# A change to a kernel

A Trainium2 kernel in Tile. Each change is traced through the code before it is run; then its result is given, and at the end why.

## The inputs

From the reference program:

~~~python
kernel_name = 'mk_sandwich_d2_jaxref_r8_c09c84'
~~~

The reference program's inputs, by name, type and shape:

~~~text
L0_attn_x: float32 [16, 512, 128]
L0_attn_w_qkv: float32 [3072, 128]
L0_attn_w_out: float32 [128, 1024]
L0_ffn_centroids: float32 [8, 128]
L0_ffn_ln_g: float32 [128]
L0_ffn_ln_b: float32 [128]
L0_ffn_w1: float32 [8, 128, 512]
L0_ffn_b1: float32 [8, 512]
L0_ffn_w2: float32 [8, 512, 128]
L0_ffn_b2: float32 [8, 128]
L1_attn_Wqkv: float32 [128, 384]
L1_attn_bqkv: float32 [384]
L1_attn_Wout: float32 [128, 128]
L1_attn_bout: float32 [128]
L1_ffn_W1: float32 [128, 512]
L1_ffn_b1: float32 [512]
L1_ffn_quantum_phases: float32 [512]
L1_ffn_quantum_weights_real: float32 [512]
L1_ffn_quantum_weights_imag: float32 [512]
L1_ffn_W2: float32 [512, 128]
L1_ffn_b2: float32 [128]
~~~

## The kernel

This version passes the check below. Parts that the changes do not touch are left out, as marked.

~~~python
import math
from contextlib import ExitStack
import numpy as np
import concourse.bass as bass
import concourse.tile as tile
from concourse import mybir
from concourse._compat import with_exitstack
from concourse.masks import make_identity
F32 = mybir.dt.float32
I32 = mybir.dt.int32
F32R = mybir.dt.float32r
BF16 = mybir.dt.bfloat16
AF = mybir.ActivationFunctionType
ALU = mybir.AluOpType
AX = mybir.AxisListType
PSUM = bass.MemoryType.PSUM
AFTER = mybir.DependencyInfo(mybir.DependencyClass.Sync, mybir.DependencyReason.DATA)
DRAM = bass.MemoryType.DRAM
P = 128
B, T, C = 16, 512, 128
NTB = T // P
NT = B * NTB
LN_EPS = 1e-5
RMS_EPS = 1e-6
H0, D0, WIN = 16, 64, 32
QT = 64
KW = QT + WIN
NEG = -1e30
# ... lines 29 to 37 stand in the diff
TWO_PI = 2.0 * math.pi
INV_2PI = 1.0 / TWO_PI
ROUND = 12582912.0
PI_A = 6.28125
PI_B = TWO_PI - PI_A
PI_IN = 3.1415925
TURN = 6.283185
def constants():
    t = np.arange(T, dtype=np.float32)
    def angles(d):
        inv = (1.0 / np.float32(10000.0) ** (np.arange(0, d, 2, dtype=np.float32) / np.float32(d))).astype(np.float32)
        return np.outer(t, inv).astype(np.float32).T
    a = angles(D0)
    rope0 = np.tile(np.stack([np.cos(a), np.sin(a)], 1), (4, 1, 1))
    a = angles(D1)
    rope1 = np.stack([np.cos(a), np.sin(a)], 1)
    rope1 = np.tile(np.repeat(rope1, H1 // 4, 0), (8, 1, 1))
    q, k = np.arange(QT)[:, None], np.arange(KW)[None, :]
    inside = (k >= q) & (k <= q + WIN)
    mask = np.stack([inside & (k + QT * i >= WIN) for i in range(T // QT)], 1)
    mask = np.where(mask, 0.0, NEG).reshape(QT, NTB, 2, KW).transpose(0, 2, 1, 3)
# ... lines 59 to 72 stand in the diff
        self.tc, self.nc, self.a = tc, tc.nc, a
        self.keep = ctx.enter_context(tc.tile_pool(name="keep", bufs=1))
        self.small = ctx.enter_context(tc.tile_pool(name="small", bufs=3))
    def const(self, shape, name, dtype=F32):
        return self.keep.tile(shape, dtype, name=name, tag=name)
def per_token(ap, n=P):
    return ap.unsqueeze(2).to_broadcast([ap.shape[0], ap.shape[1], n])
def stats(net, x4, name):
    nc, k = net.nc, x4.shape[1]
    st = net.small.tile([P, k, 6], F32, name=f"st_{name}", tag="st")
# ... lines 83 to 87 left out
def coeffs(net, mv, mul, add, name, r=None, nm=None):
    nc, k = net.nc, mv.shape[1]
    v = net.small.tile([P, k], F32, name=f"v_{name}", tag="cv")
    if r is None:
        r = net.small.tile([P, k], F32, name=f"r_{name}", tag="cr")
        nm = net.small.tile([P, k], F32, name=f"nm_{name}", tag="cnm")
    nc.vector.tensor_scalar(v, mv[:, :, 1], mul, add, op0=ALU.mult, op1=ALU.add)
    nc.gpsimd.tensor_tensor(r, v, net.mhalf[:, 0:1].to_broadcast([P, k]), ALU.pow)
    nc.vector.scalar_tensor_tensor(nm, mv[:, :, 0], -1.0, r, op0=ALU.mult, op1=ALU.mult)
    return r, nm
def scaled(net, out4, x4, r, nm):
    for j in range(x4.shape[1]):
        net.nc.vector.tensor_scalar(
            out4[:, j, :], x4[:, j, :], r[:, j : j + 1], nm[:, j : j + 1], op0=ALU.mult, op1=ALU.add
        )
def normed(net, pool, x4, name, mul=1.0, add=LN_EPS):
    r, nm = coeffs(net, stats(net, x4, name), mul, add, name)
    z = pool.tile([P, x4.shape[1], C], F32, name=f"z_{name}", tag="z")
# ... lines 106 to 110 left out
def normed_in(net, x4, name, out, scale=None, mul=1.0, add=LN_EPS):
# ... lines 112 to 120 left out
    nc.vector.tensor_scalar(v, mv[:, :, 1], mul, add, op0=ALU.mult, op1=ALU.add)
    r = net.small.tile([P, k], F32, name=f"r_{name}", tag="cr")
    nc.gpsimd.tensor_tensor(r, v, net.mhalf[:, 0:1].to_broadcast([P, k]), ALU.pow)
    yield 2
    nm = net.small.tile([P, k], F32, name=f"nm_{name}", tag="cnm")
    nc.vector.scalar_tensor_tensor(nm, mv[:, :, 0], -1.0, r, op0=ALU.mult, op1=ALU.mult)
    for j in range(k):
        if scale:
            scale(out[:, j, :], x4[:, j, :], r[:, j : j + 1], nm[:, j : j + 1])
        else:
            nc.gpsimd.tensor_scalar(
                out[:, j, :], x4[:, j, :], r[:, j : j + 1], nm[:, j : j + 1], op0=ALU.mult, op1=ALU.add
            )
def run_due(tasks, now):
    for task in list(tasks):
        if task[0] <= now:
            lag = next(task[1], None)
            if lag is None:
                tasks.remove(task)
            else:
                task[0] = now + lag
def transposed(net, psum, z4, name, tag):
    ps = psum.tile([P, T], F32, name=f"tp_{name}", tag=tag)
    for j in range(z4.shape[1]):
        net.nc.tensor.transpose(ps[:, j * P : (j + 1) * P], z4[:, j, :], net.ident)
    return ps
def setup(net):
    nc, a = net.nc, net.a
    net.x = []
    for b in range(B):
        xb = net.const([P, NTB, C], f"x{b}")
        net.x.append(xb)
    net.load_x = lambda b: nc.sync.dma_start(out=net.x[b], in_=a["L0_attn_x"][b].rearrange("(j p) d -> p j d", p=P))
    net.load_x(0)
    net.ident = net.const([P, P], "ident")
    make_identity(nc, net.ident)
    net.mhalf = net.const([P, 1], "mhalf")
    nc.gpsimd.memset(net.mhalf, -0.5)
    net.ones = net.const([P, P], "ones")
    nc.gpsimd.memset(net.ones, 1.0)
    net.zr = net.const([P, B, NTB], "zr")
# ... lines 162 to 168 stand in the diff
    at = 0
    net.col_at = {}
    for key, n in (
        ("L0_ffn_b1", E * FC), ("L1_ffn_b1", FC), ("L1_ffn_quantum_phases", FC),
        ("L1_ffn_quantum_weights_real", FC), ("L1_ffn_quantum_weights_imag", FC),
        ("L0_ffn_ln_g", 1), ("L0_ffn_ln_b", 1), ("L0_ffn_centroids", E),
    ):
        src = a[key]
        if key == "L0_ffn_b1":
# ... lines 178 to 180 left out
        nc.scalar.dma_start(out=rows[at : at + n, :], in_=src)
        net.col_at[key] = (at, n)
        at += n
    net.cols = net.const([P, P], "pcol")
    with net.tc.tile_pool(name="ps_setup", bufs=1, space=PSUM) as ps:
        pt = ps.tile([P, P], F32, name="pt_cols")
        nc.tensor.transpose(pt, rows, net.ident)
        nc.vector.tensor_copy(net.cols, pt)
    def col(key):
        i, n = net.col_at[key]
        return net.cols[:, i : i + n]
    net.col = col
def windowed_attention(net):
    nc, tc, a = net.nc, net.tc, net.a
    NU, NP, NC = 2 * B, H0 // 4, H0 * D0 // P
    HALF = D0 // 2
    with ExitStack() as ctx:
        wp = ctx.enter_context(tc.tile_pool(name="w0", bufs=1))
        rope = wp.tile([P, 2, T], F32, name="rope0")
        nc.scalar.dma_start(out=rope, in_=a["c_rope0"])
        mask = wp.tile([P, 2, NTB, KW], BF16, name="mask0")
        eye = wp.tile([P, P], BF16, name="eye0")
        nc.vector.tensor_copy(eye, net.ident)
        wqk = wp.tile([P, 2, NG, 2, P], F32, name="wqk")
        wv = wp.tile([P, H0 * D0], F32, name="wv")
        wo = wp.tile([P, NC, C], F32, name="wo0")
        with tc.tile_pool(name="wload", bufs=1) as lp, tc.tile_pool(name="ps_w", bufs=2, space=PSUM) as ps:
# ... lines 208 to 210 left out
            raw = lp.tile([P, 2 * NG, 2, C], F32, name="raw_qk")
# ... lines 212 to 220 left out
            for g in range(NG):
                pt = ps.tile([P, 2, 2, P], F32, name=f"pw_{g}", tag="pw")
# ... lines 223 to 226 left out
            for g in range(NC // 4):
                pt = ps.tile([P, 4, P], F32, name=f"pwv_{g}", tag="pw")
# ... lines 229 to 231 left out
            for g in range(NC // 4):
                pt = ps.tile([P, 4, P], F32, name=f"pwo_{g}", tag="pw")
# ... lines 234 to 245 left out
        tok = ctx.enter_context(tc.tile_pool(name="tok0", bufs=2))
        rp = ctx.enter_context(tc.tile_pool(name="turn0", bufs=2))
        up = ctx.enter_context(tc.tile_pool(name="unit0", bufs=2))
        sp = ctx.enter_context(tc.tile_pool(name="s0", bufs=3))
        dp = ctx.enter_context(tc.tile_pool(name="far0", bufs=3, space=DRAM))
        ps_s = ctx.enter_context(tc.tile_pool(name="ps0_s", bufs=1, space=PSUM))
        ps_q = ctx.enter_context(tc.tile_pool(name="ps0_q", bufs=1, space=PSUM))
        ps_x = ctx.enter_context(tc.tile_pool(name="ps0_x", bufs=3, space=PSUM))
        ps_o = ctx.enter_context(tc.tile_pool(name="ps0_o", bufs=1, space=PSUM))
        xnT, ao, oT, pairs, tasks = {}, {}, {}, {}, []
        def by_scalar(out, x, r, nm):
            nc.scalar.activation(out, x, AF.Identity, bias=nm, scale=r)
        def prepare(b):
# ... lines 259 to 261 left out
            pz = transposed(net, ps_x, z, f"a{b}", "x")
# ... lines 263 to 266 left out
        def project(u, kind, g):
            b, half = divmod(u, 2)
            n = f"{u}_{kind}_{g}"
            ps = ps_q.tile([P, 2, T], F32, name=f"pq_{n}", tag="q")
# ... lines 271 to 278 left out
            far = dp.tile([2, 2, 2, HALF, T], F32, name=f"far_{n}", tag="far")
# ... lines 280 to 283 left out
            at = kind * WIN
# ... lines 285 to 288 left out
        def values(u, j):
            b, half = divmod(u, 2)
            pv = ps_x.tile([P, T], F32, name=f"pv_{u}_{j}", tag="x")
            nc.tensor.matmul(
                pv, lhsT=xnT[b][:, WIN + j * P : WIN + (j + 1) * P], rhs=wv[:, half * T : (half + 1) * T],
                start=True, stop=True,
            )
            nc.scalar.copy(v_odd[u % 2][:, j, :], pv)
            if j == NTB - 1:
                odd, even = v_odd[u % 2], v_even[u % 2]
                nc.sync.dma_start(out=even[:64, 1:, :], in_=odd[64:, : NTB - 1, :])
                nc.sync.dma_start(out=even[64 : 64 + WIN, :, :], in_=odd[:WIN, :, :])
                nc.sync.dma_start(out=even[WIN:64, 0, :], in_=odd[P - WIN :, NTB - 1, :])
        def score(n):
# ... lines 303 to 305 left out
            for c in range(2):
                for r in range(2):
                    at = slice(64 * r, 64 * r + 64)
# ... lines 309 to 312 left out
            for j in range(NTB):
                for c in range(2):
                    t = j * P + c * 64
                    for r in range(2):
                        at = slice(64 * r, 64 * r + 64)
# ... lines 318 to 339 left out
        def turn(n):
            pr = pairs[n]
            prT = sp.tile([P, 2, 2, NTB, QT], F32, name=f"prT_{n}", tag="prT")
            pt = [ps_x.tile([P, 2, NTB, QT], F32, name=f"pt_{n}_{c}", tag="x") for c in range(2)]
            for r in range(2):
                for j in range(NTB):
                    for c in range(2):
                        at = slice(QT * c, QT * c + QT)
# ... lines 348 to 351 left out
        def products(n):
            u, p = divmod(n, NP)
            prT = pairs.pop(n)
            if p == 0:
                oT[u] = up.tile([P, NP, T], F32, name=f"oT_{u}", tag="oT")
            po = ps_o.tile([P, T], F32, name=f"po_{n}", tag="o")
            for j in range(NTB):
                for c in range(2):
                    v = (v_even, v_odd)[c][u % 2]
                    t = j * P + c * 64
                    for r in range(2):
                        at = (2 * p + r) * D0
                        nc.tensor.matmul(
                            po[D0 * r : D0 * r + D0, t : t + 64], lhsT=v[:KW, j, at : at + D0],
                            rhs=prT[:KW, c, r, j, :], start=True, stop=True,
                        )
            nc.vector.tensor_copy(oT[u][:, p, :], po)
        def project_out(u, part):
            b, half = divmod(u, 2)
            pf = ps_x.tile([P, 2, C], F32, name=f"pf_{u}_{part}", tag="x")
            o = oT[u]
            for i in range(2):
                j = 2 * part + i
# ... lines 375 to 379 left out
            if half == 0 and part == 0:
                ao[b] = tok.tile([P, NTB, C], F32, name=f"ao_{b}", tag="ao")
            to = ao[b][:, 2 * part : 2 * part + 2, :]
            if half == 0:
                nc.scalar.copy(to, pf)
            else:
                nc.vector.tensor_tensor(to, to, pf, ALU.add)
        def close(b):
            xb, o = net.x[b], ao.pop(b)
            yield 1
            yield from normed_in(net, o, f"ao{b}", o)
            nc.gpsimd.tensor_tensor(xb, xb, o, ALU.add)
            yield 1
            mv = stats(net, xb, f"e{b}")
            yield 1
            coeffs(net, mv, 1.0, LN_EPS, f"y{b}", net.yr[:, b, :], net.ynm[:, b, :])
            coeffs(net, mv, 1.0 + LN_EPS, LN_EPS * LN_EPS, f"ez{b}", net.zr[:, b, :], net.znm[:, b, :])
            yield 1
# ... lines 398 to 403 stand in the diff
            nc.scalar.activation(
# ... lines 405 to 418 stand in the diff
            for n in range(-NP - 2, NP * (NU + 2) + 16):
                u, p = divmod(n, NP)
                if 0 <= n - 1 < NP * NU:
                    weigh(n - 1)
                if 0 <= n < NP * NU:
                    score(n)
                ahead, k = divmod(n + NP + 2, NP)
                if ahead < NU:
                    kind, g = ((1, 0), (0, 0), (1, 1), (0, 1))[k]
                    task = project(ahead, kind, g)
                    tasks.append([n + next(task), task])
                if 0 <= u + 1 < NU and p >= 2:
                    values(u + 1, p - 1)
                if p == 0 and 0 <= u - 2 < NU:
                    project_out(u - 2, 1)
                    if u % 2:
                        tasks.append([n, close((u - 2) // 2)])
                if 0 <= n - 2 < NP * NU:
                    products(n - 2)
                if 0 <= n - 1 < NP * NU:
                    turn(n - 1)
                if 0 <= u + 1 < NU and p % 2:
                    values(u + 1, p // 2 * 3)
                if p == 2 and 0 <= u - 1 < NU:
                    project_out(u - 1, 0)
                if p == 0 and u % 2 and (u + 3) // 2 < B:
# ... lines 445 to 605 stand in the diff
    KR = 6 * D1
    with ExitStack() as ctx:
        wp = ctx.enter_context(tc.tile_pool(name="w1", bufs=1))
        raw = wp.tile([P, 3, H1, D1], F32, name="raw1")
        nc.sync.dma_start(out=raw, in_=a["L1_attn_Wqkv"].rearrange("c (s h d) -> c s h d", s=3, h=H1))
        rope = wp.tile([P, 2, T], F32, name="rope1")
        nc.scalar.dma_start(out=rope, in_=a["c_rope1"])
        w = wp.tile([P, 2, 2, 2, 2, HD, HQ], F32, name="wqk1")
        for half in range(2):
            for kind in range(2):
                of = raw[:, kind, :, half * HD : half * HD + HD].rearrange("c (z s r) d -> c r z d s", z=2, r=2)
                for r in range(2):
                    for z in range(2):
                        nc.vector.tensor_copy(w[:, half, kind, r, z], of[:, r, z])
        bias = wp.tile([P, 2], F32, name="bias1")
        bq = a["L1_attn_bqkv"].rearrange("(k z s r d o) -> k r z d s o", k=3, z=2, s=HQ, r=2, o=1)
        for half in range(2):
            for kind in range(2):
                for r in range(2):
                    for z in range(2):
                        at = ((kind * 2 + r) * 2 + z) * HD * HQ
                        nc.scalar.dma_start(
                            out=bias[at : at + HD * HQ, half : half + 1],
                            in_=bq[kind, r, z, half * HD : half * HD + HD],
                        )
        vbias = wp.tile([P, 1, H1 * D1], F32, name="vbias")
        nc.sync.dma_start(
            out=vbias[:, 0, :], in_=a["L1_attn_bqkv"].rearrange("(o n) -> o n", o=1)[:, 2 * C :].to_broadcast([P, C])
        )
        wo = wp.tile([P, C], F32, name="wo1")
        nc.sync.dma_start(out=wo, in_=a["L1_attn_Wout"])
        bout = wp.tile([P, 1, C], F32, name="bout")
        nc.sync.dma_start(
            out=bout[:, 0, :], in_=a["L1_attn_bout"].rearrange("(o c) -> o c", o=1).to_broadcast([P, C])
        )
        ones_row = net.ones[: H1, :]
        qs = [wp.tile([P, HQ, T], F32R, name=f"qs{i}") for i in range(5)]
        ks = [wp.tile([P, HQ, T], F32R, name=f"ks{i}") for i in range(5)]
# ... lines 644 to 656 left out
        dp = ctx.enter_context(tc.tile_pool(name="far1", bufs=2, space=DRAM))
        tok = ctx.enter_context(tc.tile_pool(name="tok1", bufs=2))
        rp = ctx.enter_context(tc.tile_pool(name="rope1p", bufs=1))
        op = ctx.enter_context(tc.tile_pool(name="out1", bufs=1))
        up = ctx.enter_context(tc.tile_pool(name="unit1", bufs=2))
        ep = ctx.enter_context(tc.tile_pool(name="e1", bufs=12))
        ps_s = ctx.enter_context(tc.tile_pool(name="ps1_s", bufs=2, space=PSUM))
        ps_e = ctx.enter_context(tc.tile_pool(name="ps1_e", bufs=3, space=PSUM))
        ps_o = ctx.enter_context(tc.tile_pool(name="ps1_o", bufs=1, space=PSUM))
# ... lines 666 to 669 left out
        def arrive(b):
            xb = net.x[b]
            hb = tok.tile([P, NTB, C], F32, name=f"hb_{b}", tag="fo")
            for j in range(NTB):
                n = b * NTB + j
                nc.gpsimd.indirect_dma_start(
                    out=hb[:, j, :], out_offset=None, in_=net.back,
                    in_offset=bass.IndirectOffsetOnAxis(ap=net.slots[:, n : n + 1], axis=0),
# ... lines 678 to 689 left out
        def project(b):
# ... lines 691 to 693 left out
            pz = two_banks(f"tp_f{b}")[:, 0, :]
# ... lines 695 to 700 left out
            ps = two_banks(f"pqk_{b}")
# ... lines 702 to 800 left out
                e = ep.tile([P, T], F32, name=f"ex_{b}_{k}_{r}", tag="ex")
# ... lines 802 to 821 left out
            sc = op.tile([P, T * H1 // P], F32, name=f"sc_{b}", tag="sc")
# ... lines 823 to 829 left out
            far = dp.tile([H1, 1, T], F32, name=f"far_{b}", tag="far")
# ... lines 831 to 844 left out
        heaps, nms, outs, weights, tasks = {}, {}, [], [], []
# ... lines 846 to 869 left out
def sine_ffn(net, out):
    nc, tc, a = net.nc, net.tc, net.a
    with ExitStack() as ctx:
        wp = ctx.enter_context(tc.tile_pool(name="w2", bufs=1))
        w1 = wp.tile([P, FF], F32, name="w1f")
        nc.sync.dma_start(out=w1, in_=a["L1_ffn_W1"])
        w2 = wp.tile([P, FC, C], F32, name="w2f")
        nc.sync.dma_start(out=w2, in_=a["L1_ffn_W2"].rearrange("(f p) d -> p f d", p=P))
        b2 = wp.tile([P, C], F32, name="b2f")
        nc.sync.dma_start(out=b2, in_=a["L1_ffn_b2"].rearrange("(o c) -> o c", o=1).to_broadcast([P, C]))
        b1, theta = net.col("L1_ffn_b1"), net.col("L1_ffn_quantum_phases")
        wr, wi = net.col("L1_ffn_quantum_weights_real"), net.col("L1_ffn_quantum_weights_imag")
        def column(name):
            return wp.tile([P, FC], F32, name=name)
# ... lines 884 to 905 left out
        nc.vector.scalar_tensor_tensor(base, b1, 0.1, r, op0=ALU.mult, op1=ALU.add)
        nc.vector.tensor_scalar(base, base, INV_2PI, None, op0=ALU.mult)
        tok = ctx.enter_context(tc.tile_pool(name="tok2", bufs=3))
        hp = ctx.enter_context(tc.tile_pool(name="hidden2", bufs=2))
        up = ctx.enter_context(tc.tile_pool(name="unit2", bufs=5))
        ps_t = ctx.enter_context(tc.tile_pool(name="ps2_t", bufs=1, space=PSUM))
        ps_h = ctx.enter_context(tc.tile_pool(name="ps2_h", bufs=5, space=PSUM))
        ps_o = ctx.enter_context(tc.tile_pool(name="ps2_o", bufs=2, space=PSUM))
# ... lines 914 to 916 left out
        def enter(b):
# ... lines 918 to 920 left out
            pz = transposed(net, ps_t, z, f"g{b}", "t")
            zTs[b] = tok.tile([P, T], F32, name=f"zT2_{b}", tag="zT")
            nc.scalar.copy(zTs[b], pz)
        def hidden(b, f):
            u = f"{b}_{f}"
            if f == 0:
                hTs[b] = hp.tile([P, FC, T], F32, name=f"hT2_{b}", tag="hT")
            ph = ps_h.tile([P, T], F32, name=f"ph2_{u}", tag="h")
            nc.tensor.matmul(ph, lhsT=w1[:, f * P : (f + 1) * P], rhs=zTs[b], start=True, stop=True)
            turns = up.tile([P, T], F32, name=f"turns_{u}", tag="turns")
            nc.scalar.activation(turns, ph, AF.Identity, bias=base[:, f : f + 1], scale=0.1 * INV_2PI)
            yield 1
            whole = up.tile([P, T], F32, name=f"whole_{u}", tag="whole")
            nc.vector.tensor_scalar(whole, turns, ROUND, -ROUND, op0=ALU.add, op1=ALU.add)
            nc.gpsimd.tensor_tensor(turns, turns, whole, ALU.subtract)
            yield 1
            nc.scalar.activation(turns, turns, AF.Sin, scale=TURN)
            yield 1
            nc.vector.scalar_tensor_tensor(whole, turns, amp[:, f : f + 1], ph, op0=ALU.mult, op1=ALU.add)
            yield 1
            nc.scalar.activation(hTs[b][:, f, :], whole, AF.Relu, bias=b1[:, f : f + 1])
        def leave(b):
            xb, hT = net.x[b], hTs[b]
            po = ps_o.tile([P, NTB, C], F32, name=f"po2_{b}", tag="o")
            for j in range(NTB):
                for f in range(FC):
                    nc.tensor.matmul(
                        po[:, j, :], lhsT=hT[:, f, j * P : (j + 1) * P], rhs=w2[:, f, :],
                        start=(f == 0), stop=(f == FC - 1),
                    )
                yield 1
            o = tok.tile([P, NTB, C], F32, name=f"go_{b}", tag="go")
            nc.vector.tensor_tensor(o, po, b2.unsqueeze(1).to_broadcast([P, NTB, C]), ALU.add)
# ... lines 954 to 957 left out
        tasks = []
        with tc.manual_schedule():
            for now in range(-6, FC * B + 20):
                b, f = divmod(now, FC)
                if 0 <= b < B:
                    tasks.append([now, hidden(b, f)])
                for at, what in ((6, enter), (-FC - 4, leave)):
                    b, f = divmod(now + at, FC)
                    if f == 0 and 0 <= b < B:
                        tasks.append([now, what(b)])
                run_due(tasks, now)
            assert not tasks
@with_exitstack
# ... lines 971 to 978 stand in the diff
    for _ in attention:
        pass
    sine_ffn(net, out)
def kernel(**inputs):
    import concourse.bacc as bacc
    from concourse.bass_utils import run_bass_kernel_spmd as run
    nc = bacc.Bacc("TRN2", target_bir_lowering=False, num_devices=1)
    arrays, a = {}, {}
    for name, x in {**inputs, **constants()}.items():
        x = np.ascontiguousarray(x)
        arrays[f"in_{name}_dram"] = x
        a[name] = nc.dram_tensor(f"in_{name}_dram", x.shape, mybir.dt.from_np(x.dtype), kind="ExternalInput").ap()
    out = nc.dram_tensor("out_dram", (B, T, C), F32, kind="ExternalOutput").ap()
# ... lines 992 to 995 left out
~~~

## The check

Each version is built for the chip and then run in the instruction-level simulator with its race detector on. The run must end, and the outputs must be finite and agree with the reference within bounds. A version can fail by a data race, a semaphore race, a deadlock, NaN or inf, wrong values, a read of memory that it has not written, or a refusal by the build. The simulator fills memory that was never written with NaN and refuses most reads of bytes that still belong to an earlier tile. Tile gives a tile its slot at its first write; tiles of one tag take their slots in the order in which the code first writes them, while other ready work may be reordered; a deadlock over slots is found when the kernel is built.

## Change 1, to the kernel above

~~~diff
--- before.py
+++ after.py
@@ -29,9 +29,11 @@
 E, FF = 8, 512
 CAP = B * T // E
 FC = FF // P
-SHIFTS = list(range(27, -1, -3))
-NC0 = 3
-NCR = 7
+SHIFTS = list(range(29, 1, -3)) + [0]
+NR = len(SHIFTS)
+NCAND = 8
+HR = 32
+FAR = 3.4028234663852886e38
 H1, D1 = 16, 8
 NG, NJ, PADH = 4, 4, 32
 SCALE1 = D1 ** -0.5
@@ -59,14 +61,24 @@
     mask = np.concatenate([mask, mask])
     i = np.arange(P)
     tri = i[:, None] < i[None, :]
-    cand = [0xBFFFFFFF, 0x00000000, 0x40000000]
-    for s in SHIFTS:
-        cand += [j << s for j in range(1, NCR + 1)]
-    cand = np.tile(np.array(cand, np.uint32).view(np.int32), (P, 1))
+    c, g = i // B, i % B
+    u = (c.astype(np.uint32) << SHIFTS[0]).astype(np.uint32)
+    first = np.where(u >> 31, u ^ np.uint32(1 << 31), ~u)
+    steps = [first] + [np.where(c < 4, c, 0) << x if x == 0 else c << x for x in SHIFTS[1:]]
+    steps = np.stack(steps, 1).astype(np.uint32).view(np.int32)
+    cc = np.arange(NCAND)
+    weight = np.stack([np.where((cc > 0) & ((cc < 4) | (x > 0)), 2.0 ** x, 0.0) for x in SHIFTS])
+    weight = np.tile(weight.reshape(1, -1), (P, 1))
+    pick = c[:, None] == cc[None, :]
+    same = c[:, None] == c[None, :]
+    lower = same & (g[:, None] < g[None, :])
+    hr = np.tile(np.arange(HR)[None, :], (P, 1))
+    slot = i[:, None] + P * cc[None, :]
+    route = np.concatenate([weight, pick, same, lower, tri, hr, hr + 1, slot, i[:, None]], 1)
     f = np.float32
     return {
         "c_rope0": rope0.astype(f), "c_rope1": rope1.astype(f), "c_mask": mask.astype(f),
-        "c_tri": tri.astype(f), "c_cand": cand,
+        "c_steps": steps, "c_route": route.astype(f),
     }
 class Net:
     def __init__(self, ctx, tc, a):
@@ -162,7 +174,6 @@
     net.znm = net.const([P, B, NTB], "znm")
     net.yr = net.const([P, B, NTB], "yr")
     net.ynm = net.const([P, B, NTB], "ynm")
-    net.scores = net.const([P, E, NT], "scores")
     net.slots = net.const([P, NT], "slots", I32)
     rows = net.const([P, P], "prow")
     nc.gpsimd.memset(rows, 0.0)
@@ -398,6 +409,7 @@
             z = tok.tile([P, NTB, C], F32, name=f"z_e{b}", tag="z")
             for j in range(NTB):
                 by_scalar(z[:, j, :], xb[:, j, :], net.zr[:, b, j : j + 1], net.znm[:, b, j : j + 1])
+            nc.sync.dma_start(out=net.seen[b * T : b * T + T, :].rearrange("(j p) d -> p j d", p=P), in_=z)
             yield 2
             pz = transposed(net, ps_x, z, f"e{b}", "x")
             nT = tok.tile([P, T], F32, name=f"nT_{b}", tag="nT")
@@ -405,14 +417,11 @@
                 nT, pz, AF.Identity, bias=net.col("L0_ffn_ln_b"), scale=net.col("L0_ffn_ln_g")
             )
             yield 1
-            pe = ps_x.tile([P, NTB, E], F32, name=f"pe_{b}", tag="x")
-            for j in range(NTB):
-                nc.tensor.matmul(
-                    pe[:, j, :], lhsT=nT[:, j * P : (j + 1) * P], rhs=net.col("L0_ffn_centroids"), start=True, stop=True
-                )
-            nc.vector.tensor_copy(
-                net.scores[:, :, b * NTB : (b + 1) * NTB].rearrange("p e j -> p j e"), pe
-            )
+            pe = ps_x.tile([E, T], F32, name=f"pe_{b}", tag="x")
+            nc.tensor.matmul(pe, lhsT=net.col("L0_ffn_centroids"), rhs=nT, start=True, stop=True)
+            sc = tok.tile([E, T], F32, name=f"sc_{b}", tag="sc")
+            nc.vector.tensor_copy(sc, pe)
+            nc.sync.dma_start(out=net.scores[:, b, :], in_=sc)
         with tc.manual_schedule():
             for _ in prepare(0):
                 pass
@@ -445,161 +454,276 @@
                     tasks.append([n, prepare((u + 3) // 2)])
                 run_due(tasks, n)
             assert not tasks
-def assignment(net):
-    nc, tc, a = net.nc, net.tc, net.a
-    with ExitStack() as ctx:
-        kp = ctx.enter_context(tc.tile_pool(name="route", bufs=1))
-        rp = ctx.enter_context(tc.tile_pool(name="round", bufs=2))
-        ps = ctx.enter_context(tc.tile_pool(name="ps_route", bufs=2, space=PSUM))
-        cand = kp.tile([P, NC0 + NCR * len(SHIFTS)], I32, name="cand")
-        nc.sync.dma_start(out=cand, in_=a["c_cand"])
-        tri = kp.tile([P, P], F32, name="tri")
-        nc.sync.dma_start(out=tri, in_=a["c_tri"])
-        ones = kp.tile([P, E * NT], F32, name="ones_row")
-        nc.gpsimd.memset(ones, 1.0)
-        free = kp.tile([P, NT], F32, name="free")
-        nc.gpsimd.memset(free, 1.0)
-        take = kp.tile([P, E, NT], F32, name="take")
-        def reached(score, f, n, name):
-            cmp = rp.tile([P, n, NT], F32, name=f"cmp_{name}", tag=f"cmp{n}")
-            nc.vector.tensor_tensor(
-                cmp, score.unsqueeze(1).to_broadcast([P, n, NT]), f.unsqueeze(2).to_broadcast([P, n, NT]), ALU.is_ge
-            )
-            cnt = rp.tile([P, n], F32, name=f"cnt_{name}", tag=f"cnt{n}")
-            nc.vector.tensor_reduce(cnt, cmp, AX.X, ALU.add)
-            tot = ps.tile([P, n], F32, name=f"tot_{name}", tag="tot")
-            nc.tensor.matmul(tot, lhsT=net.ones, rhs=cnt, start=True, stop=True)
-            ok = rp.tile([P, n], F32, name=f"ok_{name}", tag=f"ok{n}")
-            got = rp.tile([P, 1], F32, name=f"got_{name}", tag="got")
-            nc.vector.tensor_scalar(ok, tot, float(CAP), None, op0=ALU.is_ge, op1=ALU.add, accum_out=got)
-            return got
-        def before(x, n, name):
-            inside = ps.tile([P, n], F32, name=f"in_{name}", tag="inside")
-            nc.tensor.matmul(inside, lhsT=tri, rhs=x, start=True, stop=True)
-            whole = ps.tile([P, n], F32, name=f"wh_{name}", tag="whole")
-            nc.tensor.matmul(whole, lhsT=net.ones, rhs=x, start=True, stop=True)
-            upto = rp.tile([P, n], F32, name=f"up_{name}", tag=f"upto{n}")
-            nc.vector.tensor_tensor_scan(upto, ones[:, :n], whole, 0.0, op0=ALU.mult, op1=ALU.add)
-            nc.vector.tensor_tensor(upto, upto, whole, ALU.subtract)
-            nc.vector.tensor_tensor(upto, upto, inside, ALU.add)
-            return upto
-        for e in range(E - 1):
-            own = net.scores[:, e, :]
-            gone = rp.tile([P, NT], F32, name=f"gone_{e}", tag="gone")
-            nc.vector.tensor_scalar(gone, free, -1.0, 3.4028234663852886e38, op0=ALU.add, op1=ALU.mult)
-            score = rp.tile([P, NT], F32, name=f"score_{e}", tag="score")
-            nc.vector.tensor_tensor(score, own, gone, ALU.add)
-            got = reached(score, cand[:, :NC0].bitcast(F32), NC0, f"{e}")
-            flip = rp.tile([P, 1], I32, name=f"flip_{e}", tag="flip")
-            nc.vector.tensor_scalar(flip, got, 2.0, -1.0, op0=ALU.is_ge, op1=ALU.add)
-            odd = rp.tile([P, 1], F32, name=f"odd_{e}", tag="odd")
-            nc.vector.scalar_tensor_tensor(odd, flip, -2.0, got, op0=ALU.mult, op1=ALU.add)
-            cur = rp.tile([P, 1], I32, name=f"cur_{e}", tag="cur")
-            nc.vector.tensor_scalar(cur, odd, -2.0, float(2 ** 30), op0=ALU.add, op1=ALU.mult)
-            for n, shift in enumerate(SHIFTS):
-                c = cand[:, NC0 + NCR * n : NC0 + NCR * (n + 1)]
-                f = rp.tile([P, NCR], I32, name=f"f_{e}_{n}", tag="f")
-                nc.vector.tensor_scalar(f, c, cur, flip, op0=ALU.bitwise_or, op1=ALU.bitwise_xor)
-                got = reached(score, f.bitcast(F32), NCR, f"{e}_{n}")
-                bits = rp.tile([P, 1], I32, name=f"bits_{e}_{n}", tag="bits")
-                nc.vector.tensor_scalar(bits, got, float(2 ** shift), None, op0=ALU.mult)
-                new = rp.tile([P, 1], I32, name=f"cur_{e}_{n}", tag="cur")
-                nc.vector.tensor_tensor(new, cur, bits, ALU.bitwise_or)
-                cur = new
-            least = rp.tile([P, 1], I32, name=f"least_{e}", tag="least")
-            nc.vector.tensor_tensor(least, cur, flip, ALU.bitwise_xor)
-            th = least.bitcast(F32)
-            above = rp.tile([P, NT], F32, name=f"above_{e}", tag="above")
-            n_above = rp.tile([P, 1], F32, name=f"n_above_{e}", tag="n_above")
-            nc.vector.scalar_tensor_tensor(above, own, th, free, op0=ALU.is_gt, op1=ALU.mult, accum_out=n_above)
-            equal = rp.tile([P, NT], F32, name=f"equal_{e}", tag="equal")
-            nc.vector.scalar_tensor_tensor(equal, own, th, free, op0=ALU.is_equal, op1=ALU.mult)
-            tot = ps.tile([P, 1], F32, name=f"tot_above_{e}", tag="tot")
-            nc.tensor.matmul(tot, lhsT=net.ones, rhs=n_above, start=True, stop=True)
-            open_ = rp.tile([P, 1], F32, name=f"open_{e}", tag="open")
-            nc.vector.tensor_scalar(open_, tot, -1.0, float(CAP), op0=ALU.mult, op1=ALU.add)
-            rank = before(equal, NT, f"eq{e}")
-            nc.vector.scalar_tensor_tensor(equal, rank, open_, equal, op0=ALU.is_lt, op1=ALU.mult)
-            nc.vector.tensor_tensor(take[:, e, :], above, equal, ALU.add)
-            nc.vector.tensor_tensor(free, free, take[:, e, :], ALU.subtract)
-        nc.vector.tensor_copy(take[:, E - 1, :], free)
-        flat = take.rearrange("p e n -> p (e n)")
-        place = before(flat, E * NT, "slot")
-        nc.vector.tensor_tensor(place, place, flat, ALU.mult)
-        slot = rp.tile([P, NT], F32, name="slot_f", tag="slot_f")
-        nc.vector.tensor_reduce(slot, place.rearrange("p (e n) -> p n e", e=E), AX.X, ALU.add)
-        nc.vector.tensor_copy(net.slots, slot)
 def experts(net):
     nc, tc, a = net.nc, net.tc, net.a
     HT = CAP // 2
+    NS = CAP // P
     with ExitStack() as ctx:
-        dp = ctx.enter_context(tc.tile_pool(name="dram_e", bufs=1, space=DRAM))
-        sent = dp.tile([B * T, C], F32, name="sent")
-        back = net.back
-        zp = ctx.enter_context(tc.tile_pool(name="ez", bufs=4))
-        assignment(net)
-        kp = ctx.enter_context(tc.tile_pool(name="ek", bufs=1))
-        wp = ctx.enter_context(tc.tile_pool(name="ew", bufs=3))
-        ep = ctx.enter_context(tc.tile_pool(name="ee", bufs=2))
-        b2 = kp.tile([P, E, C], F32, name="b2_all")
-        nc.sync.dma_start(
-            out=b2, in_=a["L0_ffn_b2"].rearrange("(o e) d -> o e d", o=1).to_broadcast([P, E, C])
-        )
-        scattered = []
-        for b in range(B):
-            z = zp.tile([P, NTB, C], F32, name=f"z_s{b}", tag="z")
-            for j in range(NTB):
-                nc.scalar.activation(
-                    z[:, j, :], net.x[b][:, j, :], AF.Identity,
-                    bias=net.znm[:, b, j : j + 1], scale=net.zr[:, b, j : j + 1],
+        kp = ctx.enter_context(tc.tile_pool(name="route", bufs=1))
+        fp = ctx.enter_context(tc.tile_pool(name="field", bufs=1))
+        dp = ctx.enter_context(tc.tile_pool(name="field2", bufs=2))
+        op = ctx.enter_context(tc.tile_pool(name="own", bufs=2))
+        rp = ctx.enter_context(tc.tile_pool(name="round", bufs=2))
+        wp = ctx.enter_context(tc.tile_pool(name="ew", bufs=2))
+        xp = ctx.enter_context(tc.tile_pool(name="ex", bufs=2))
+        ep = ctx.enter_context(tc.tile_pool(name="ee", bufs=1))
+        ps_c = ctx.enter_context(tc.tile_pool(name="ps_c", bufs=2, space=PSUM))
+        ps_r = ctx.enter_context(tc.tile_pool(name="ps_r", bufs=1, space=PSUM))
+        ps_i = ctx.enter_context(tc.tile_pool(name="ps_i", bufs=1, space=PSUM))
+        ps_t = ctx.enter_context(tc.tile_pool(name="ps_et", bufs=1, space=PSUM))
+        ps_h = ctx.enter_context(tc.tile_pool(name="ps_eh", bufs=2, space=PSUM))
+        ps_o = ctx.enter_context(tc.tile_pool(name="ps_eo", bufs=1, space=PSUM))
+        with tc.manual_schedule():
+            steps = kp.tile([P, NR], I32, name="steps")
+            nc.scalar.dma_start(out=steps, in_=a["c_steps"])
+            widths = [NR * NCAND, NCAND, P, P, P, HR, HR, NS, 1]
+            route = kp.tile([P, sum(widths)], F32, name="route_c")
+            nc.scalar.dma_start(out=route, in_=a["c_route"])
+            at = np.cumsum([0] + widths)
+            weight, pick, same, lower, tri, hr0, hr1, slot_no, row_no = (
+                route[:, at[i] : at[i + 1]] for i in range(len(widths))
+            )
+            owns = {}
+            def load_own(e):
+                owns[e] = op.tile([P, T], F32, name=f"own_{e}", tag="own")
+                nc.scalar.dma_start(
+                    out=owns[e],
+                    in_=net.scores[e].rearrange("(o b) t -> o b t", o=1).to_broadcast([NCAND, B, T]),
                 )
-            for j in range(NTB):
-                n = b * NTB + j
-                one = nc.gpsimd.indirect_dma_start(
-                    out=sent, out_offset=bass.IndirectOffsetOnAxis(ap=net.slots[:, n : n + 1], axis=0),
-                    in_=z[:, j, :], in_offset=None,
-                )
-                tc.declare_no_dep(one.ins, group="scatter", reason="rows of different tokens")
-                tc.add_to_no_dep_group("scatter", one.ins)
-                scattered.append(one.ins.name)
-        with tc.tile_pool(name="ps_et", bufs=2, space=PSUM) as ps_t, tc.tile_pool(
-            name="ps_eh", bufs=3, space=PSUM
-        ) as ps_h, tc.tile_pool(name="ps_eo", bufs=3, space=PSUM) as ps_o:
+            load_own(0)
+            load_own(1)
+            ones = fp.tile([P, T], F32, name="ones_row")
+            nc.gpsimd.memset(ones, 1.0)
+            gone = fp.tile([P, T], F32, name="gone")
+            nc.gpsimd.memset(gone, 0.0)
+            slots = kp.tile([P, NT], F32, name="slots_f")
+            nc.gpsimd.memset(slots, 0.0)
             b1 = net.col("L0_ffn_b1")
-            for e in range(E):
+            weights = {}
+            def load_weights(e):
                 w1 = wp.tile([P, FF], F32, name=f"w1_{e}", tag="w1")
                 nc.sync.dma_start(out=w1, in_=a["L0_ffn_w1"][e])
                 w2 = wp.tile([P, FC, C], F32, name=f"w2_{e}", tag="w2")
                 nc.sync.dma_start(out=w2, in_=a["L0_ffn_w2"][e].rearrange("(f p) d -> p f d", p=P))
-                for h in range(2):
-                    u = f"{e}_{h}"
-                    at = e * CAP + h * HT
-                    xe = ep.tile([P, HT // P, C], F32, name=f"xe_{u}", tag="xe")
-                    read = nc.sync.dma_start(out=xe, in_=sent[at : at + HT, :].rearrange("(j p) d -> p j d", p=P))
-                    for name in scattered:
-                        tc.add_manual_dep(read.ins, name, AFTER)
-                    pz = transposed(net, ps_t, xe, f"x{u}", "t")
-                    xT = ep.tile([P, HT], F32, name=f"xT_{u}", tag="xT")
-                    nc.vector.tensor_scalar(
-                        xT, pz, net.col("L0_ffn_ln_g"), net.col("L0_ffn_ln_b"), op0=ALU.mult, op1=ALU.add
+                b2 = wp.tile([P, 1, C], F32, name=f"b2_{e}", tag="b2")
+                nc.sync.dma_start(out=b2[:, 0, :], in_=a["L0_ffn_b2"][e : e + 1, :].to_broadcast([P, C]))
+                weights[e] = w1, w2, b2
+            def serve(e, take):
+                yield 1
+                pt = ps_r.tile([P, NTB, B], F32, name=f"pt_{e}", tag="r")
+                for q in range(NTB):
+                    nc.tensor.transpose(pt[:, q, :], take[:B, q * P : (q + 1) * P], net.ident[:B, :B])
+                tk = rp.tile([P, NT], F32, name=f"tk_{e}", tag="tk")
+                nc.scalar.copy(tk.rearrange("p (g q) -> p q g", q=NTB), pt)
+                yield 1
+                pc = ps_r.tile([P, 2, NT], F32, name=f"pc_{e}", tag="r")
+                nc.tensor.matmul(pc[:, 0, :], lhsT=tri, rhs=tk, start=True, stop=True)
+                nc.tensor.matmul(pc[:, 1, :], lhsT=net.ones, rhs=tk, start=True, stop=True)
+                upto = rp.tile([P, NT], F32, name=f"upto_{e}", tag="upto")
+                yield 1
+                nc.vector.tensor_tensor_scan(upto, ones[:, :NT], pc[:, 1, :], 0.0, op0=ALU.mult, op1=ALU.add)
+                rank = rp.tile([P, NT], F32, name=f"rank_{e}", tag="rank")
+                nc.vector.tensor_tensor(rank, upto, pc[:, 1, :], ALU.subtract)
+                yield 1
+                nc.vector.tensor_tensor(rank, rank, pc[:, 0, :], ALU.add)
+                nc.vector.scalar_tensor_tensor(rank, rank, 1.0, tk, op0=ALU.add, op1=ALU.mult)
+                yield 1
+                hi = rp.tile([P, NT], F32, name=f"hi_{e}", tag="hi")
+                nc.vector.tensor_scalar(
+                    hi, rank, 1.0 / HR, -1.0 / HR - 0.5 * (HR - 1) / HR, op0=ALU.mult, op1=ALU.add
+                )
+                nc.vector.tensor_scalar(hi, hi, ROUND, -ROUND, op0=ALU.add, op1=ALU.add)
+                lo = rp.tile([P, NT], F32, name=f"lo_{e}", tag="lo")
+                nc.vector.scalar_tensor_tensor(lo, hi, -float(HR), rank, op0=ALU.mult, op1=ALU.add)
+                is_lo = dp.tile([P, NT, HR], BF16, name=f"is_lo_{e}", tag="is_lo")
+                nc.gpsimd.tensor_tensor(
+                    is_lo, per_token(lo, HR), hr1.unsqueeze(1).to_broadcast([P, NT, HR]), ALU.subtract
+                )
+                nc.scalar.activation(is_lo, is_lo, AF.Square)
+                nc.scalar.activation(is_lo, is_lo, AF.Relu, bias=1.0, scale=-1.0)
+                is_hi = dp.tile([P, NT, HR], BF16, name=f"is_hi_{e}", tag="is_hi")
+                part = NT // 4
+                for i in range(4):
+                    n = slice(part * i, part * (i + 1))
+                    yield 1
+                    nc.vector.tensor_tensor(
+                        is_hi[:, n, :], per_token(hi[:, n], HR),
+                        hr0.unsqueeze(1).to_broadcast([P, part, HR]), ALU.is_equal
                     )
-                    hT = ep.tile([P, FC, HT], F32, name=f"hT_{u}", tag="hT")
-                    for f in range(FC):
-                        ph = ps_h.tile([P, HT], F32, name=f"ph_{u}_{f}", tag="h")
-                        nc.tensor.matmul(ph, lhsT=w1[:, f * P : (f + 1) * P], rhs=xT, start=True, stop=True)
+                    nc.scalar.activation(is_hi[:, n, :], is_hi[:, n, :], AF.Copy, scale=row_no)
+                yield 1
+                before = fp.tile([P, NS, NT], BF16, name=f"before_{e}", tag="before")
+                nc.vector.tensor_tensor(
+                    before, upto.unsqueeze(1).to_broadcast([P, NS, NT]), per_token(slot_no, NT), ALU.is_le
+                )
+                yield 1
+                nn = rp.tile([P, NS], F32, name=f"nn_{e}", tag="nn")
+                nc.vector.tensor_reduce(nn, before, AX.X, ALU.add)
+                nc.vector.scalar_tensor_tensor(tk, tk, float(e * CAP - 1), rank, op0=ALU.mult, op1=ALU.add)
+                pi = ps_i.tile([P, NS], F32, name=f"pi_{e}", tag="i")
+                for i in range(NT // 8):
+                    for n in range(8 * i, 8 * i + 8):
+                        for k in range(NTB):
+                            nc.tensor.matmul(
+                                pi[HR * k : HR * (k + 1), :], lhsT=is_lo[:, n, :], rhs=is_hi[:, n, k::NTB],
+                                start=(n == 0), stop=(n == NT - 1),
+                            )
+                    if i == 0:
+                        nc.gpsimd.tensor_tensor(slots, slots, tk, ALU.add)
+                    yield 1
+                idx = kp.tile([P, NS], I32, name=f"idx_{e}", tag=f"idx_{e}")
+                nc.vector.scalar_tensor_tensor(idx, nn, float(P), pi, op0=ALU.mult, op1=ALU.add)
+                while done[0] < e - 1:
+                    yield 1
+                xe = xp.tile([P, NS, C], F32, name=f"xe_{e}", tag="xe")
+                for i in range(NS):
+                    nc.gpsimd.indirect_dma_start(
+                        out=xe[:, i, :], out_offset=None, in_=net.seen,
+                        in_offset=bass.IndirectOffsetOnAxis(ap=idx[:, i : i + 1], axis=0),
+                    )
+                    if i % 2:
+                        yield 1
+                yield 3
+                fetched.append((e, xe))
+            fetched, done = [], [0]
+            def values():
+                pieces = 0
+                def piece(*args, **kw):
+                    nonlocal pieces
+                    nc.tensor.matmul(*args, **kw)
+                    pieces += 1
+                    return pieces % 3 == 0
+                for e in range(E):
+                    while not fetched:
+                        yield
+                    which, xe = fetched.pop(0)
+                    assert which == e
+                    w1, w2, b2 = weights[e]
+                    for h in range(2):
+                        u = f"{e}_{h}"
+                        pz = transposed(net, ps_t, xe[:, 4 * h : 4 * h + 4, :], f"x{u}", "t")
+                        xT = ep.tile([P, HT], F32, name=f"xT_{u}", tag="xT")
                         nc.scalar.activation(
-                            hT[:, f, :], ph, AF.Gelu_apprx_tanh, bias=b1[:, e * FC + f : e * FC + f + 1]
+                            xT, pz, AF.Identity, bias=net.col("L0_ffn_ln_b"), scale=net.col("L0_ffn_ln_g")
                         )
-                    ho = ep.tile([P, HT // P, C], F32, name=f"ho_{u}", tag="ho")
-                    for j in range(HT // P):
-                        po = ps_o.tile([P, C], F32, name=f"po_{u}_{j}", tag="o")
+                        yield
+                        hT = ep.tile([P, FC, HT], F32, name=f"hT_{u}", tag="hT")
                         for f in range(FC):
-                            nc.tensor.matmul(
-                                po, lhsT=hT[:, f, j * P : (j + 1) * P], rhs=w2[:, f, :],
-                                start=(f == 0), stop=(f == FC - 1),
+                            ph = ps_h.tile([P, HT], F32, name=f"ph_{u}_{f}", tag="h")
+                            for j in range(HT // P):
+                                if piece(
+                                    ph[:, j * P : (j + 1) * P], lhsT=w1[:, f * P : (f + 1) * P],
+                                    rhs=xT[:, j * P : (j + 1) * P], start=True, stop=True,
+                                ) and j < HT // P - 1:
+                                    yield
+                            nc.scalar.activation(
+                                hT[:, f, :], ph, AF.Gelu_apprx_tanh, bias=b1[:, e * FC + f : e * FC + f + 1]
                             )
-                        nc.vector.tensor_tensor(ho[:, j, :], po, b2[:, e, :], ALU.add)
-                    nc.scalar.dma_start(out=back[at : at + HT, :].rearrange("(j p) d -> p j d", p=P), in_=ho)
+                        po = ps_o.tile([P, HT // P, C], F32, name=f"po_{u}", tag="o")
+                        for j in range(HT // P):
+                            for f in range(FC):
+                                if piece(
+                                    po[:, j, :], lhsT=hT[:, f, j * P : (j + 1) * P], rhs=w2[:, f, :],
+                                    start=(f == 0), stop=(f == FC - 1),
+                                ):
+                                    yield
+                        ho = ep.tile([P, HT // P, C], F32, name=f"ho_{u}", tag="ho")
+                        nc.vector.tensor_tensor(ho, po, b2.to_broadcast([P, HT // P, C]), ALU.add)
+                        at = e * CAP + h * HT
+                        nc.sync.dma_start(
+                            out=net.back[at : at + HT, :].rearrange("(j p) d -> p j d", p=P), in_=ho
+                        )
+                    done[0] += 1
+                    if e + 2 < E:
+                        load_weights(e + 2)
+            load_weights(0)
+            load_weights(1)
+            tasks, now = [], 0
+            worker = values()
+            def count(score, f, name):
+                hit = dp.tile([P, T], BF16, name=f"hit_{name}", tag="hit")
+                cnt = rp.tile([P, 1], F32, name=f"cnt_{name}", tag="cnt")
+                nc.vector.tensor_scalar(hit, score, f.bitcast(F32), None, op0=ALU.is_ge, op1=ALU.add, accum_out=cnt)
+                tot = ps_c.tile([P, NCAND], F32, name=f"tot_{name}", tag="tot")
+                nc.tensor.matmul(tot, lhsT=cnt.to_broadcast([P, P]), rhs=pick, start=True, stop=True)
+                return tot
+            score = owns[0]
+            for e in range(E - 1):
+                f, cur = steps[:, 0:1], None
+                pre = None
+                for r in range(NR):
+                    name = f"{e}_{r}"
+                    tot = count(score, f, name)
+                    if r:
+                        new = rp.tile([P, 1], I32, name=f"cur_{name}", tag="cur")
+                        nc.vector.tensor_tensor(new, cur, bits, ALU.bitwise_xor)
+                        cur = new
+                    if r == 0:
+                        if e + 1 < E - 1:
+                            pre = dp.tile([P, T], F32, name=f"pre_{e}", tag="pre")
+                            nc.gpsimd.tensor_tensor(pre, owns.pop(e + 1), gone, ALU.add)
+                    run_due(tasks, now)
+                    next(worker)
+                    now += 1
+                    enough = rp.tile([P, NCAND], F32, name=f"enough_{name}", tag="enough")
+                    got = rp.tile([P, 1], F32, name=f"got_{name}", tag="got")
+                    nc.vector.scalar_tensor_tensor(
+                        enough, tot, float(CAP), weight[:, NCAND * r : NCAND * (r + 1)], op0=ALU.is_ge, op1=ALU.mult,
+                        accum_out=got,
+                    )
+                    bits = rp.tile([P, 1], I32, name=f"bits_{name}", tag="bits")
+                    if r == 0:
+                        nc.vector.tensor_scalar(bits, got, -2.0 ** 31, None, op0=ALU.add)
+                        flip = rp.tile([P, 1], I32, name=f"flip_{name}", tag="flip")
+                        nc.vector.tensor_scalar(
+                            flip, bits, 31, 1, op0=ALU.arith_shift_right, op1=ALU.logical_shift_right
+                        )
+                        cur = flip
+                    else:
+                        nc.vector.tensor_scalar(bits, got, 1.0, None, op0=ALU.mult)
+                    f = rp.tile([P, 1], I32, name=f"f_{name}", tag="f")
+                    if r + 1 < NR:
+                        nc.vector.tensor_scalar(
+                            f, steps[:, r + 1 : r + 2], bits, cur, op0=ALU.bitwise_xor, op1=ALU.bitwise_xor
+                        )
+                    else:
+                        nc.vector.tensor_tensor(f, cur, bits, ALU.bitwise_xor)
+                th = f.bitcast(F32)
+                n2 = rp.tile([P, 2], F32, name=f"n2_{e}", tag="n2")
+                above = fp.tile([P, T], F32, name=f"above_{e}", tag="above")
+                nc.vector.tensor_scalar(above, score, th, None, op0=ALU.is_gt, op1=ALU.add, accum_out=n2[:, 0:1])
+                equal = fp.tile([P, T], F32, name=f"equal_{e}", tag="equal")
+                nc.vector.tensor_scalar(equal, score, th, None, op0=ALU.is_equal, op1=ALU.add, accum_out=n2[:, 1:2])
+                pn = ps_c.tile([P, 1], F32, name=f"pn_{e}", tag="tot")
+                nc.tensor.matmul(pn, lhsT=same, rhs=n2[:, 0:1], start=True, stop=False)
+                nc.tensor.matmul(pn, lhsT=lower, rhs=n2[:, 1:2], start=False, stop=True)
+                upto = fp.tile([P, T], F32, name=f"upto_eq{e}", tag="upto_eq")
+                nc.vector.tensor_tensor_scan(upto, ones, equal, 0.0, op0=ALU.mult, op1=ALU.add)
+                if pre is not None:
+                    nc.vector.scalar_tensor_tensor(pre, above, -FAR, pre, op0=ALU.mult, op1=ALU.add)
+                open_ = rp.tile([P, 1], F32, name=f"open_{e}", tag="open")
+                nc.vector.tensor_scalar(open_, pn, -1.0, float(CAP), op0=ALU.mult, op1=ALU.add)
+                nc.vector.scalar_tensor_tensor(equal, upto, open_, equal, op0=ALU.is_le, op1=ALU.mult)
+                if pre is not None:
+                    nc.vector.scalar_tensor_tensor(pre, equal, -FAR, pre, op0=ALU.mult, op1=ALU.add)
+                    score = pre
+                nc.gpsimd.tensor_tensor(above, above, equal, ALU.add)
+                take = fp.tile([P, T], F32, name=f"take_{e}", tag="take")
+                nc.scalar.activation(take, above, AF.Copy, scale=-FAR)
+                nc.gpsimd.tensor_tensor(gone, gone, take, ALU.add)
+                tasks.append([now, serve(e, above)])
+                if e + 2 < E - 1:
+                    load_own(e + 2)
+            rest = fp.tile([P, T], F32, name="rest", tag="equal")
+            nc.vector.tensor_scalar(rest, gone, 0.0, None, op0=ALU.is_equal)
+            tasks.append([now + NR, serve(E - 1, rest)])
+            going = True
+            while tasks or going:
+                run_due(tasks, now)
+                for _ in range(2):
+                    going = next(worker, "done") is None
+                now += 1
+            nc.vector.tensor_copy(net.slots, slots)
 def full_attention(net):
     nc, tc, a = net.nc, net.tc, net.a
     HS, HQ, HD = H1 // 2, H1 // 4, D1 // 2
@@ -971,8 +1095,11 @@
 def sandwich(ctx: ExitStack, tc: tile.TileContext, a: dict, out: bass.AP):
     net = Net(ctx, tc, a)
     setup(net)
+    far = ctx.enter_context(tc.tile_pool(name="dram", bufs=1, space=DRAM))
+    net.seen = far.tile([B * T, C], F32, name="seen")
+    net.scores = far.tile([E, B, T], F32, name="scores")
+    net.back = far.tile([B * T, C], F32, name="back")
     windowed_attention(net)
-    net.back = ctx.enter_context(tc.tile_pool(name="dram", bufs=1, space=DRAM)).tile([B * T, C], F32, name="back")
     attention = full_attention(net)
     next(attention)
     experts(net)
~~~

### Trace

1. Hunks in order.
- `SHIFTS` becomes 29, 26, ..., 2, 0, so `NR` = 11. `NCAND`, `HR`, `FAR` are new.
- `constants()` emits `c_steps` [128,11] int32 and `c_route`, replacing `c_tri` and `c_cand`.
- The SBUF const `net.scores` goes.
- `close` stores z to DRAM `net.seen`, and makes scores as [E,T] in PSUM tag x, SBUF tag `sc`, then DRAM `net.scores`.
- `assignment` goes. `experts` merges the threshold search, `serve` generators and a `values` worker under `manual_schedule`.
- `sandwich` creates the DRAM tiles `seen`, `scores`, `back` before attention.

2. Constants. The route widths are 88+8+128+128+128+32+32+8+1. The numpy pieces are weight 11*8, pick 8, same, lower, tri, hr, hr+1, slot 8 and i 1, in the unpacking order. In `steps`, `first` for c=4 is 0x00000000, for c=5 0x20000000, for c=1 0xDFFFFFFF. For c=0 it is 0xFFFFFFFF, a NaN pattern. Does it harm? `is_ge` against NaN yields 0 in `hit`, and the weight has `(cc > 0)`, so candidate 0 contributes nothing; no float result carries it.

3. Score path. `pe` = centroids[128,8].T @ nT[128,512] is [8,512], 2048 bytes, one bank. `sc` is copied, then stored to `net.scores[:, b, :]`; the batches cover all of [E,B,T]. `net.seen` rows b*512+j*128+p match n = 4b+j. Both are pool tiles, so the reads in `experts` are ordered by Tile behind these writes. The removed `AFTER` dependences belonged to `sent`, which was in a no-dep group; the new stores join no such group. `back` is written by `ho` before `arrive` reads it.

4. Own load. Out is [128,512], in is [8,16,512]; the counts agree and row c*16+b matches c=i//16, g=i%16. Differing ranks are already used in the printed `bias[at : at + HD * HQ, ...]` load from [4,4,1]. Slots: own_0 and own_1 fill the two; own_2 is emitted after e=0's last use of score. The last load is own_6 at e=4.

5. Search by hand. In round 0, `got` = k*2^29 and `bits` = k*2^29-2^31, which fits int32 (k=0: -2^31; k=7: 3*2^29). For k<4, `flip` is all ones shifted logically by 1, 0x7FFFFFFF; for k>=4 it is 0. `f` = step ^ bits ^ flip, which for negatives equals ~(u|c<<26). In round 1 `new` = flip ^ bits0, then bits1 = got, so f2 = step2 ^ bits1 ^ flip ^ bits0, correct. At the last round shift 0 uses candidates 1..3 only, with `(cc < 4) | (x > 0)`; bits 31 to 0 are covered once. `got` reaches 7*2^29, exact in fp32. `cur`, `bits`, `f` have two slots and each value is read no later than one generation on.

6. Count matmul: `cnt.to_broadcast([P, P])` against `pick` gives each output row the eight totals. The accumulator is F32 though `hit` is BF16, so no sum is kept narrow. The NaN-free scores include -FAR for taken tokens; own-FAR rounds to -FAR. Can FAR be subtracted twice and give -inf? `above` needs score > th, and at least 2*CAP tokens remain free through e=6, so th exceeds -FAR and a taken token is not taken again.

7. Ties. `pn` = above over the same candidate group plus equals in lower batches; `open_` = 1024-pn; inclusive `upto <= open_` takes exactly the remainder in token order. The two matmuls form one group in one bank. `pre` is built from `gone` before this expert, then receives -FAR for above and equal. `gone` is updated at the end of e, before `pre` of e+1 reads it. `rest` uses gone==0.

8. Serve. `take[:16]` transposes into pt[128,4,16]; tk at g*4+q is right. `pc` columns 64+64 have two start matmuls on disjoint columns, no later accumulation. For a taken token with r1=1: hi = round(1/32-16.5/32)=0, lo=1. With r1=1024: round(32-0.515625)=31, lo=32. Untaken: rank 0, hi=-1, lo=32; no `hr0` equals -1, so its product is zero. Differences below 32 are exact in BF16, and Relu(1-x²) is one only at zero.

9. `pi`: is slot 128j+32k+lo' placed properly? hi=4j+k is picked by `k::NTB`, eight columns, to partitions 32k. Four accumulation groups share the bank but occupy different quadrants; the PSUM page of the Trainium skill says `first_mm` clears bank × written quadrants, so `start=(n == 0)` does not disturb its neighbours. Row numbers to 127 are exact in BF16. `nn` counts tiles with inclusive upto <= slot, giving n; idx = 128n+p, within 0..8191.

10. Overlap of serves. From t0: pt t1, pc t2, is_lo t5, is_hi t6-9, before t10, matmuls t11-18, idx t19, gathers t19-22, fetched about t26. The next starts 11 ticks later. `pi` (one slot) is next written at t22, after idx at t19. `is_lo` of e+1 at t16 has the second slot; e+2 comes at t27. `before` next at t21, after its read at t11. `above` is transposed one tick after being queued, well before its next writing. No slot is requested ahead of the emission of its last reader.

11. Can the worker stall? xe_e waits until `done[0] >= e - 1`, so xe_{e-2}'s readers are emitted; expert 0 and 1 need no wait. `next(worker)` in the main loop cannot exhaust, since expert 7 is served only afterward. The closing loop ends when worker returns "done". Weights e+2 load after e's matmuls. `fetched` keeps order.

12. PSUM: 2+1+1+1+2+1 = 8 banks, full. `attention` has been advanced once; whether its `ps1` pools open beyond its first yield is in omitted lines. The old `experts` took 2+3+3 = 8 in that position too. The old route pool has three tags times two, six, but its ExitStack closes inside `assignment`, leaving eight.

13. SBUF. New expert tiles: about 3 KiB constants, 13 field, 22 field2, 4 own, 4 round, 9 weights, 8 xe, 12 ee, near 75 KiB against roughly 52 before. `sc` adds 4 KiB and `net.scores` frees 2.

14. Operand legality: GpSimd touches only SBUF (`lo`, `hr1`, `tk`, `above`). Vector ops have at most one PSUM tensor. Copy with a [P,1] `scale` and Relu with bias 1.0 fit the ScalarE affine; how the builder supplies the 1.0 is not stated.

15. No fault found. The riskiest access is the gather through `idx`, closed by `scalar_tensor_tensor(idx, nn, float(P), pi, ...)` over a fully written `pi` and the tracked `seen` tile. The residual doubts are SBUF space and a builder rule on an operand form. The forecast is a pass.

Verdict before the run: it passes the check (chance of passing: 73 in 100).

### Result

The version produced NaN or inf.

~~~text
NonfiniteError: steps_14341 has 16 nan elements, 12.5%
~~~

## Trying a fix

The message counts 16 NaN elements, 12.5% of 128, in a view of `steps`: one column with one bad candidate group. Round 0 reads `steps[:, 0:1]` through `f.bitcast(F32)` as the scalar of `is_ge`. Partitions 0 to 15 have c=0, so u=0, its top bit is clear, and `first` takes `~u` = 0xFFFFFFFF, a NaN. Step 2 computed that pattern but dismissed it, because `(cc > 0)` gives candidate 0 no weight; the operand itself is still read as a float. The line `first = np.where(...)` set it off. A repair has to supply any finite pattern there. Changing the table leaves the count and weights alone. Later columns are only xored in as integers; round 0 chooses at least candidate 1 for ordinary scores, so later candidates stay finite.

~~~diff
--- before.py
+++ after.py
@@ -65,4 +65,5 @@
     u = (c.astype(np.uint32) << SHIFTS[0]).astype(np.uint32)
     first = np.where(u >> 31, u ^ np.uint32(1 << 31), ~u)
+    first = np.where(c == 0, np.uint32(0xFF7FFFFF), first)
     steps = [first] + [np.where(c < 4, c, 0) << x if x == 0 else c << x for x in SHIFTS[1:]]
     steps = np.stack(steps, 1).astype(np.uint32).view(np.int32)
~~~

Pattern 0xFF7FFFFF is -FAR, so column 0 holds only finite floats; candidate 0 counts every token, and its weight of zero still removes it from `got`. No other round reads that column, and no tile or slot changes. The remaining risk is a fault hidden until now, since the run stopped at the first count: the shifts that make `flip`, the interleaved `pi` groups, or the gathers through `idx`. By hand these hold, so a pass is more likely than not. Chance of passing: 72 in 100.

The patched version passed the check.

The pass confirms that the NaN rows of column 0 were the only fault this check met: none of the hidden faults feared in the forecast showed. That later candidates stay finite depends on the scores, whose inputs are not printed; the pass bears it out for these inputs. The patched version was not run on a chip. The patch makes the operand itself finite, which is what the check asked for. If a comparison with NaN gives 0 or 1, the threshold found is the same with and without the patch, since candidate 0 has no weight; in that case the patch only quiets the check. It adds no ordering and gives up no overlap and no part of the change. Any other finite pattern in those rows would serve as well, since candidate 0 has no weight.

## Why change 1 failed

The rule that decides is the printed check's own: a version fails by NaN or inf, and this is not limited to outputs, so an operand that a zero weight later masks is still refused.

Before the change the first round read `cand = [0xBFFFFFFF, 0x00000000, 0x40000000]`, all finite as float32. There was no candidate 0, so no lane held the complement of zero.

On a chip the NaN is likely harmless. If `is_ge` against NaN gives 0 or 1, the count stays finite, `pick` sends it only to column 0, and the zero weight drops it. Not run.

The trace in hindsight. Step 2 went wrong. It reached the pattern, "For c=0 it is 0xFFFFFFFF, a NaN pattern", and closed it with "no float result carries it". Two things were assumed without checking: that only a result counts, and that `is_ge` against NaN yields 0.

Step 2 should have followed the pattern to its reader: `f, cur = steps[:, 0:1], None`, then `f.bitcast(F32)` in `count`. There the integer pattern becomes a float operand in the very first round, on every schedule. The masking by `weight` protects the threshold, not the operand.

Step 15's "No fault found" follows from that closing, and its residual doubts over space and operand forms point elsewhere; the patched version passed with both unchanged. Step 5's bit arithmetic stands, and so does the slot reasoning of step 10.

To carry over. When a threshold search over float bit patterns reads integer constants through `bitcast(F32)`, list every lane's pattern, unused lanes included, and look for an exponent of all ones: with a nonzero mantissa it is NaN, with a zero mantissa inf. A zero weight applied later does not hide a NaN operand from this check.
